# A change to a kernel

A Trainium2 kernel in raw Bass. Each change is traced through the code before it is run; then its result is given, and at the end why.

## The inputs

From the reference program:

~~~python
kernel_name = 'mk_adj_preln_d1_adj_r2_b2a7dd'
_drawn_inputs = setup_inputs
def setup_inputs(seed: int=0):
    np.random.seed(seed)
    _w = jnp.asarray
    def _rec_inputs():
        import jax
        import jax.numpy as jnp
        _gk = jax.random.key(seed)
        x = 7.22e-05 + 1 * jax.random.normal(jax.random.fold_in(_gk, 1), (4096, 512), jnp.float32)
        _a = jax.random.bernoulli(jax.random.fold_in(_gk, 2), 0.00195312, (4096, 4096))
        _a = jnp.logical_or(_a, jnp.swapaxes(_a, -1, -2))
        _a = jnp.logical_or(_a, jnp.eye(4096, dtype=bool))
        _af = _a.astype(jnp.float32)
        adj = _af
        return (x, adj)
    x, adj = _rec_inputs()
    def _L0_gnn_setup():
        import jax, jax.numpy as jnp
        import numpy as np
        N = 4096
        D = 512
        key = jax.random.key(seed)
        ks = jax.random.split(key, 13)
        w_scale = 1.0 / np.sqrt(D)
        inp = {'query': jax.random.normal(ks[0], (N, D), dtype=jnp.float32), 'key': jax.random.normal(ks[1], (N, D), dtype=jnp.float32), 'value': jax.random.normal(ks[2], (N, D), dtype=jnp.float32), 'adj_matrix': jax.random.randint(ks[3], (N, N), 0, 2).astype(jnp.float32), 'Wq': jax.random.normal(ks[4], (D, D), dtype=jnp.float32) * w_scale, 'bq': jax.random.normal(ks[5], (D,), dtype=jnp.float32) * 0.01, 'Wk': jax.random.normal(ks[6], (D, D), dtype=jnp.float32) * w_scale, 'bk': jax.random.normal(ks[7], (D,), dtype=jnp.float32) * 0.01, 'Wv': jax.random.normal(ks[8], (D, D), dtype=jnp.float32) * w_scale, 'bv': jax.random.normal(ks[9], (D,), dtype=jnp.float32) * 0.01, 'Wm': jax.random.normal(ks[10], (D, D), dtype=jnp.float32) * w_scale, 'bm': jax.random.normal(ks[11], (D,), dtype=jnp.float32) * 0.01}
        return inp
    _L0_gnn_all = _L0_gnn_setup()
    _L0_gnn_in = {k: v for k, v in _L0_gnn_all.items() if k in ('key', 'value', 'Wq', 'bq', 'Wk', 'bk', 'Wv', 'bv', 'Wm', 'bm')}
    del _L0_gnn_all
    return {'x': x, 'adj': adj, 'L0_gnn_key': _L0_gnn_in['key'], 'L0_gnn_value': _L0_gnn_in['value'], 'L0_gnn_Wq': _L0_gnn_in['Wq'], 'L0_gnn_bq': _L0_gnn_in['bq'], 'L0_gnn_Wk': _L0_gnn_in['Wk'], 'L0_gnn_bk': _L0_gnn_in['bk'], 'L0_gnn_Wv': _L0_gnn_in['Wv'], 'L0_gnn_bv': _L0_gnn_in['bv'], 'L0_gnn_Wm': _L0_gnn_in['Wm'], 'L0_gnn_bm': _L0_gnn_in['bm']}
def setup_inputs(seed=0):
    import zlib
    import numpy as np
    out = dict(_drawn_inputs(seed))
    spreads = {}
    factors = {'L0_gnn_bq': 64.0, 'L0_gnn_bk': 64.0, 'L0_gnn_bv': 6.089, 'L0_gnn_bm': 5.69}
    for name, (base, spread) in spreads.items():
        noise = np.random.default_rng([zlib.crc32(name.encode()), seed]).standard_normal(out[name].shape)
        drawn = base * np.exp(spread * noise) if base else spread * noise
        out[name] = jnp.asarray(drawn.astype(out[name].dtype))
    for name, factor in factors.items():
        out[name] = (out[name] * factor).astype(out[name].dtype)
    return out
~~~

## The kernel

This version passes the check below. Parts that the changes do not touch are left out, as marked.

~~~python
import concourse.bass as bass
from concourse import mybir
from contextlib import ExitStack
def adjacency_attention(nc, x, adj, key, value, Wq, bq, Wk, bk, Wv, bv, Wm, bm, out):
    fp32 = mybir.dt.float32
    fp16 = mybir.dt.float16
    bf16 = mybir.dt.bfloat16
    i32 = mybir.dt.int32
    ALU = mybir.AluOpType
    ACT = mybir.ActivationFunctionType
    X = mybir.AxisListType.X
    P = 128
    N, D = x.shape
    M = key.shape[0]
    ND = D // P
# ... lines 16 to 18 left out
    PAIRS = 4
# ... lines 20 to 26 left out
    OPS = 7
    HALF = D // 2
    EPS = 1e-5
    ROOT = float(N) ** 0.5
    TOP = 8192.0
# ... lines 32 to 42 left out
    with ctx:
        def sb(name, shape, dt=fp32):
            return ctx.enter_context(nc.sbuf_tensor(name, shape, dt))
        def sem(name):
            return ctx.enter_context(nc.semaphore(name))
# ... lines 48 to 62 left out
        xq = sb("xq", [P, 2, D])
        xr = sb("xr", [P, D])
        row = sb("row", [P, 2, D], fp16)
        ho = sb("ho", [P, 2, 2, ND, P], fp16)
        cs = sb("cs", [P, 4, HALF])
# ... lines 68 to 73 left out
        wmax = sb("wmax", [P, 4])
        gmax = sb("gmax", [1, 8])
        ast, bst = sb("ast", [P, 8]), sb("bst", [P, 8])
        kst = sb("kst", [P, 8])
# ... lines 78 to 102 left out
        Mb = [bank("M0"), bank("M1")]
        XB = bank("XB")
# ... lines 105 to 112 left out
        Wv_sb = vflat[:, 2048:4096].rearrange("p (k d) -> p k d", k=ND)
# ... lines 114 to 127 left out
        K_HOME = {1: zt, 2: [adjb[:, :, :].rearrange("p i n -> p (i n)"), qflat[:, 2048:4096]],
# ... lines 129 to 137 left out
        KT_BANKS = [O[1], Se, O[0], XB]
        KROUNDS = 2 * OPS * G
        a_scrap = qh[:, :, :, :].rearrange("p o h d -> p (o h d)").bitcast(bf16)[:, 0:2048]
        d_scrap = vhome.bitcast(bf16)
        vout = xr[:, :].bitcast(fp16).rearrange("p (h d) -> p h d", h=2)
        V_HOME = [zt[0], zt[1], oflat[:, 2048:4096], qflat[:, 2048:4096]]
        V_ROWS = [2, 3, 0, 1]
# ... lines 145 to 152 left out
        add_job(END, 1, ("Q", 3))
        for b in range(1, SB):
# ... lines 155 to 160 stand in the diff
        FIRST_THROUGH = 4
        IN_AT = {0: [6, 7]}
# ... lines 163 to 167 left out
        def out_block(n, i):
            if 0 <= n < UNITS and (n // PAIRS) % G == G - 1:
                return n // SPAN * BLK + 2 * (n % PAIRS) + i
            return None
        LAST = UNITS + 4
        AUX = [("prep", k) for k in range(FIRST_THROUGH)]
        for it in range(LAST):
# ... lines 175 to 179 left out
        A_PREP = {k: a for a, (w, k) in enumerate(AUX) if w == "prep"}
        A_OUT = {k: a for a, (w, k) in enumerate(AUX) if w == "out"}
# ... lines 182 to 184 left out
        w_in = [sem(f"w_in{k}") for k in range(ND)]
        m_in, wv_in, bm_in, b_in = sem("m_in"), sem("wv_in"), sem("bm_in"), sem("b_in")
        kt_in = [[sem(f"kt_in{g}_{h}") for h in range(2)] for g in range(G)]
        vt_in = [sem(f"vt_in{n}") for n in range(4)]
        x_in = [sem(f"x_in{s}") for s in range(2)]
        x2_in = [sem(f"x2_in{k}") for k in range(2)]
        stored = [sem(f"stored{s}") for s in range(2)]
        adj_in = [sem(f"adj_in{i}") for i in range(2)]
        pT_in = [sem(f"pT_in{k}") for k in range(4)]
        k_in = [sem(f"k_in{o}") for o in range(OPS)]
        kd_out = [sem(f"kd_out{o}") for o in range(OPS)]
        v_in = [sem(f"v_in{s}") for s in range(VS)]
# ... lines 197 to 203 stand in the diff
        start_mm, start_hi, start_act, start_dve = sem("start_mm"), sem("start_hi"), sem("start_act"), sem("start_dve")
        w_rows = sem("w_rows")
        ksq_a, ksq_d, vsq, kv_out = sem("ksq_a"), sem("ksq_d"), sem("vsq"), sem("kv_out")
        part_max, gm_flat, gm_max, gm_root, gm_all = (sem("part_max"), sem("gm_flat"), sem("gm_max"),
                                                      sem("gm_root"), sem("gm_all"))
        a_small, b_small, k_small, v_small = sem("a_small"), sem("b_small"), sem("k_small"), sem("v_small")
        ounit_ready, gmw, corrd = sem("ounit_ready"), sem("gmw"), sem("corrd")
        v0_hi, v0_lo, v_hi, v_lo = sem("v0_hi"), sem("v0_lo"), sem("v_hi"), sem("v_lo")
        bn_ready, stats_ready, rstd_step, rstd_ready = sem("bn_ready"), sem("stats_ready"), sem("rstd_step"), sem("rstd_ready")
        relu_seen = sem("relu_seen")
        xn_ready, row_hi, h_lo, o_lo, dotted = sem("xn_ready"), sem("row_hi"), sem("h_lo"), sem("o_lo"), sem("dotted")
        proj, m_free = sem("proj"), sem("m_free")
        q_max, q_chain, u_chain, q_scaled = sem("q_max"), sem("q_chain"), sem("u_chain"), sem("q_scaled")
        comb, j_hi, j_lo_p = sem("comb"), sem("j_hi"), sem("j_lo_p")
        prod, pv = sem("prod"), sem("pv")
        snap, cadd, masked, absd, dropd, maxd, nbd = (sem("snap"), sem("cadd"), sem("masked"), sem("absd"),
                                                      sem("dropd"), sem("maxd"), sem("nbd"))
        expd, p_hi, p_lo, lsumd, oacc, rcpd, xr_ready, res = (sem("expd"), sem("p_hi"), sem("p_lo"), sem("lsumd"),
                                                              sem("oacc"), sem("rcpd"), sem("xr_ready"), sem("res"))
        def wait(eng, s, v):
            if v > 0:
                eng.wait_ge(s, v)
        def prod_n(n, p):
            return OPS * n + ORDER.index(p) + 1
        def v_turn(q):
# ... lines 229 to 234 stand in the diff
            return (n // PAIRS) % G
        def blk16(n, i):
            return (n // SPAN * BLK + 2 * (n % PAIRS) + i) % (2 * BLK)
        def blk8(n, i):
            return 2 * (n % PAIRS) + i
        block = ctx.enter_context(nc.Block())
        @block.sync
        def _(sp):
# ... lines 243 to 255 stand in the diff
                wait(sp, res, k - 1)
                sp.dma_start(vin[:, k % 2, :], x[k * P:(k + 1) * P, :]).then_inc(x2_in[k % 2], 16)
# ... lines 258 to 264 stand in the diff
                    if n == 0:
                        sp.wait_ge(start_mm, 15)
# ... lines 267 to 269 left out
            def job_send(n, h):
                job = JOBS[n]
                lo, hi = (0, 3) if h == 0 else (3, 7)
                wait(sp, j_lo_p, 3 * n + 2 + h)
                n0 = (job[1] // PAIRS - 1) * SPAN + 12 + job[1] % PAIRS
                wait(sp, prod, OPS * (n0 + 1))
                if n == 0:
                    sp.wait_ge(kt_mm, 2 * OPS)
                if 0 < n < PAIRS:
                    sp.wait_ge(kt_mm, KROUNDS)
                    sp.wait_ge(ksq_d, len(K_BY_DVE))
                sp.dma_start_transpose(qT[:, job[1] % PAIRS, lo:hi, :, :, :].rearrange("p o h c n -> p (o h c) n"),
                                       qh[:, lo:hi, :, :].rearrange("p o h d -> p (o h d)")).then_inc(j_out[h], 16)
# ... lines 283 to 286 left out
            def v_load(q):
# ... lines 288 to 290 left out
                if old >= 0:
                    phase, j = old // VC, old % VC
                    wait(sp, pv, 16 * (PAIRS * phase + PAIRS - 1) + VC + j + 1)
# ... lines 294 to 301 left out
            def store(k):
                wait(sp, res, k + 1)
# ... lines 304 to 348 stand in the diff
            for it in range(LAST):
                n, u, v = it, it - 1, it - 2
                p_T(it - 2, 1, 1)
                if it >= 2:
                    for k in IN_AT.get(it - 1, []):
                        prep_T(k)
                if out_block(it - 3, 0) is not None:
                    out_T(out_block(it - 3, 0))
                if it - 1 in EARLY:
                    job_send(EARLY[it - 1], 0)
                    job_send(EARLY[it - 1], 1)
                if it - 1 in END and it > 1:
                    job_send(END[it - 1], 0)
                    job_send(END[it - 1], 1)
# ... lines 363 to 408 left out
        def _(pool):
# ... lines 410 to 420 left out
            def rstd_of(k):
# ... lines 422 to 426 left out
                wait(pool, rstd_step, 2 * k + 2)
# ... lines 428 to 440 stand in the diff
                nc.gpsimd.tensor_tensor(cs[:, 1, :], cs[:, 0, :], x0a, ALU.subtract).then_inc(comb, 1)
                wait(pool, comb, 4 * n + 3)
                nc.gpsimd.tensor_tensor(cs[:, 3, :], x0b, cs[:, 1, :], ALU.subtract).then_inc(comb, 1)
            def key_combine(gi, j):
# ... lines 445 to 453 left out
                wait(pool, kt_mm, COMBO_FREE[gi][j])
                what = [(k1[:, :, 0:HALF], k0[:, :, 0:HALF]), (k1[:, :, HALF:D], k1[:, :, 0:HALF]),
                        (k1[:, :, HALF:D], cs_[0]), (k0[:, :, HALF:D], cs_[2])][j]
                if j >= 2:
                    pool.wait_ge(kc, 4 * gi + (1 if j == 2 else 3))
                nc.gpsimd.tensor_tensor(cs_[j], what[0], what[1], ALU.subtract).then_inc(kc, 1)
            def q_low(n):
# ... lines 461 to 463 left out
                nc.gpsimd.tensor_tensor(dst[:, 0:2, 1, :], x0.rearrange("p (o d) -> p o d", o=2), dst[:, 0:2, 0, :],
                                        ALU.subtract).then_inc(j_lo_p, 1)
                wait(pool, j_hi, 3 * n + 2)
                nc.gpsimd.tensor_tensor(dst[:, 2, 1, :], x1[:, HALF:D], dst[:, 2, 0, :], ALU.subtract).then_inc(j_lo_p, 1)
                wait(pool, j_hi, 3 * n + 3)
                nc.gpsimd.tensor_tensor(dst[:, 3:7, 1, :], cs[:, :, :], dst[:, 3:7, 0, :], ALU.subtract).then_inc(j_lo_p, 1)
# ... lines 470 to 476 left out
            def root_of(c, n):
                pool.wait_ge(gm_max, n)
                nc.gpsimd.tensor_tensor(gmax[0:1, c + 1:c + 2], gmax[0:1, c:c + 1], half[0:1, :], ALU.pow).then_inc(gm_root, 1)
# ... lines 480 to 489 left out
            h_low(2)
# ... lines 491 to 497 stand in the diff
            combine(0)
# ... lines 499 to 507 left out
            root_of(6, 4)
# ... lines 509 to 523 left out
            for it in range(2, LAST):
# ... lines 525 to 537 left out
                if it in V_LEVEL:
                    root_of(6, 4 + V_LEVEL[it])
# ... lines 540 to 544 left out
        def _(pe):
            def split_product(ps_, lhs, rhs, start, stop, onto=False):
                nc.tensor.matmul(ps_, lhs[0], rhs[0], start=start, stop=False, skip_group_check=onto)
# ... lines 548 to 554 stand in the diff
                        pe.wait_ge(m_free, k + 1)
                    else:
                        pe.wait_ge(res, k + 1)
                for f in range(ND):
                    last = split_product(Mb[a % 2][:, :], [ho[:, a % 2, h, f, :] for h in range(2)],
                                         [weights[:, h, f, :] for h in range(2)], f == 0, f == ND - 1)
                last.then_inc(proj, 1)
            def flat_max(c0, cols, n, bank=XB):
                pe.wait_ge(part_max, n)
                for c in range(cols):
                    last = nc.tensor.matmul(bank[0:1, c * P:(c + 1) * P], c0[:, c:c + 1], ident[:, :], start=True, stop=True)
                last.then_inc(gm_flat, 1)
            def spread_max(c, s, n, bank=XB):
                pe.wait_ge(s, n)
                nc.tensor.matmul(bank[:, 300:301], ones[0:1, :], gmax[0:1, c:c + 1], start=True, stop=True).then_inc(gm_all, 1)
# ... lines 570 to 595 left out
            def key_transposes(gi, at):
                g, o = G_ORDER[gi], K_OP[ORDER[at]]
                rows = K_HOME[g][1 if o == 2 else 0].rearrange("p (s d) -> p s d", s=4)
# ... lines 599 to 602 left out
                for c in range(2):
# ... lines 604 to 615 left out
                    last.then_inc(kt_mm, 1)
# ... lines 617 to 627 left out
            def b_product(s):
                if s == 0:
                    pe.wait_ge(wv_in, 16)
# ... lines 631 to 676 left out
            def values(n, c):
                i, j = c // VC, c % VC
                phase = n // PAIRS
# ... lines 680 to 685 left out
                if i == 0 and n % PAIRS == 0:
# ... lines 687 to 693 left out
                last.then_inc(pv, 1)
            pe.wait_ge(start_dve, ND)
# ... lines 696 to 720 stand in the diff
                for at, p in enumerate(ORDER):
                    if is_unit(n):
                        product(n, p)
                    for _ in range(AFTER[at]):
# ... lines 725 to 730 stand in the diff
                    if at == 6 and it == 0:
                        project(A_PREP[5], A_sb)
                    if at == 2 and it == 1:
                        out_bias()
                    if at == 4 and it == 1:
                        project(A_PREP[6], A_sb)
                    if at == 6 and it == 1:
                        project(A_PREP[7], A_sb)
                    if at == 5 and it in V_LEVEL:
                        l = V_LEVEL[it]
                        pe.wait_ge(v_small, 6 * l - 5)
                        flat_max(vmax[:, l:l + 1], 1, 4 + l)
                    if at == 1 and it - 1 in V_LEVEL:
                        spread_max(7, gm_root, 2 + V_LEVEL[it - 1])
                    if at == 2 and out_block(it - 3, 0) is not None:
                        project(A_OUT[out_block(it - 3, 0)], B_sb)
                    if at == 3 and it > 1:
                        for k in THROUGH_AT.get(it, []):
                            project(A_PREP[k], A_sb)
                    if at == 5 and out_block(it - 3, 1) is not None:
                        project(A_OUT[out_block(it - 3, 1)], B_sb)
        @block.scalar
        def _(act):
# ... lines 754 to 758 left out
            for k in range(ND):
                act.wait_ge(w_in[k], 32)
# ... lines 761 to 774 stand in the diff
                wait(act, q_chain, 4 * k + 4)
                nc.scalar.activation(qrow[:, k % BLK, :], qrow[:, k % BLK, :], ACT.Copy, scale=qst[:, k % BLK, 4:5])\
                    .then_inc(q_scaled, 1)
            def square_k(k):
                g, h = K_TILES[k]
                act.wait_ge(kt_in[g][h], 16)
                wait(act, ksq_a, K_BY_ACT.index(k))
                nc.scalar.activation(a_scrap, K_HOME[g][h], ACT.Square, accum_out=ksum[:, k:k + 1]).then_inc(ksq_a, 1)
            def square_v(n):
                act.wait_ge(vt_in[n], 16)
                if n < 2:
                    nc.scalar.activation(V_HOME[n], V_HOME[n], ACT.Square, accum_out=vsum[:, n:n + 1]).then_inc(vsq, 1)
                else:
                    act.wait_ge(vsq, n)
                    nc.scalar.activation(zt[0], V_HOME[n], ACT.Square, accum_out=vsum[:, n:n + 1]).then_inc(vsq, 1)
            def job_high(n):
# ... lines 791 to 797 left out
                nc.scalar.activation(qh[:, 2, 0, :], x1[:, HALF:D], ACT.Copy).then_inc(j_hi, 1)
                wait(act, j_out[1], 16 * n)
                act.wait_ge(comb, 4 * n + 4)
                nc.scalar.activation(qh[:, 3:7, 0, :], cs[:, :, :], ACT.Copy).then_inc(j_hi, 1)
            def key_high(gi, at):
                o = K_OP[ORDER[at]]
                wait(act, kd_out[o], 16 * gi)
                for c in range(2):
                    m = kt_round(gi, at, c)
                    act.wait_ge(kt_mm, m + 1)
                    nc.scalar.activation(Kb[:, o, :, 0, c, :], KT_BANKS[m % 4][:, :].rearrange("p (s n) -> p s n", s=4),
                                         ACT.Copy, scale=kst[:, 4:5]).then_inc(kt_hi, 1)
            def b_high(s):
                act.wait_ge(start_mm, 11 + s)
                act.wait_ge(b_small, 5)
# ... lines 813 to 822 stand in the diff
                nc.scalar.activation(A_sb[:, 0, s, :], A_BANKS[s][:, :], ACT.Copy, scale=ast[:, 4:5]).then_inc(start_hi, 1)
            act.wait_ge(start_mm, 6)
            act.wait_ge(a_small, 6)
            nc.scalar.activation(qbias[:, :], XB[:, :], ACT.Copy, scale=ast[:, 6:7]).then_inc(w_rows, 1)
            square_k(2)
            relu(2)
            relu(3)
# ... lines 830 to 837 stand in the diff
            act.wait_ge(k_small, 5)
            def adj_load(n, i):
                if is_unit(n):
                    wait(act, masked, 2 * (n - 1) + i + 1)
                    b = n // SPAN * BLK + 2 * (n % PAIRS) + i
                    act.dma_start(adjb[:, i, :], adj[b * P:(b + 1) * P, group(n) * GW:(group(n) + 1) * GW])\
                        .then_inc(adj_in[i], 16)
            vq = value.rearrange("(q t p) d -> q p t d", t=2, p=P)
# ... lines 846 to 848 left out
            def look(k):
                act.wait_ge(look_in, 16 * (k + 1))
                rows = kin[:, :, :].rearrange("p t d -> p (t d)")
                nc.scalar.activation(rows, rows, ACT.Square, accum_out=vsum[:, 4 + k:5 + k]).then_inc(vsq, 1)
            vv = value.rearrange("(c p) d -> c p d", p=P)
# ... lines 854 to 894 left out
            def absolute(n, i):
# ... lines 896 to 898 left out
                wait(act, maxd, 2 * n + i)
# ... lines 900 to 906 stand in the diff
                act.wait_ge(vin_in[c % 2], 16 * ((c - VC) // 2 + 1))
                wait(act, vd_out, 16 * (c - VC))
                nc.scalar.activation(vout[:, 0, :], vin[:, c % 2, :], ACT.Copy, scale=vst[v_level(c)][:, 4:5]).then_inc(v_hi, 1)
# ... lines 910 to 930 stand in the diff
                    if gi == 3 and at == 5:
                        q_scale(3)
# ... lines 933 to 936 left out
            for t in range(2):
                nc.scalar.activation(Vb[:, 4 * t:4 * t + 4, 0, :], V_HOME[2 + t].rearrange("p (j d) -> p j d", j=4),
# ... lines 939 to 1021 left out
        def _(dve):
            def ln_stats(k):
                s = k % 2
                dve.wait_ge(x_in[s], 16 * (k // 2 + 1))
                nc.vector.bn_stats(bn[:, s, :], xq[:, s, :]).then_inc(bn_ready, 1)
# ... lines 1027 to 1033 left out
            def dot(k):
                dve.wait_ge(h_lo, k + 1)
                dve.wait_ge(w_rows, 1)
                wait(dve, u_chain, 2 * (k - BLK) + 2)
                nc.vector.tensor_tensor_reduce(out=xq[:, k % 2, :], in0=xq[:, k % 2, :], in1=wrow[:, :], scale=1.0,
                                               scalar=cst[:, 0:1], op0=ALU.mult, op1=ALU.add,
                                               accum_out=cvec[:, k % BLK, 2:3]).then_inc(dotted, 1)
            def evict_q(k):
                a, kk = A_PREP[k], k % BLK
                dve.wait_ge(proj, a + 1)
                if k < BLK:
                    dve.wait_ge(w_rows, 2)
                    if k >= PAIRS:
                        dve.wait_ge(v0_lo, 2)
                else:
                    dve.wait_ge(j_lo_p, 3 * ((k - BLK) // 2 + 1))
                nc.vector.tensor_tensor(qrow[:, kk, :], Mb[a % 2][:, :], qbias[:, :], ALU.add).then_inc(m_free, 1)
                dve.wait_ge(m_free, k + 1)
                nc.vector.tensor_reduce(qst[:, kk, 0:1], qrow[:, kk, :], X, ALU.max, apply_absolute_value=True).then_inc(q_max, 1)
                dve.wait_ge(q_max, k + 1)
                nc.vector.tensor_scalar(qst[:, kk, 1:2], qst[:, kk, 0:1], ast[:, 7:8], None, ALU.max).then_inc(q_chain, 1)
                dve.wait_ge(q_chain, 4 * k + 1)
                nc.vector.tensor_scalar(qst[:, kk, 2:3].bitcast(i32), qst[:, kk, 1:2].bitcast(i32), EXPONENT, None,
                                        ALU.bitwise_and).then_inc(q_chain, 1)
                dve.wait_ge(q_chain, 4 * k + 2)
                nc.vector.reciprocal(qst[:, kk, 3:4], qst[:, kk, 2:3]).then_inc(q_chain, 1)
                dve.wait_ge(q_chain, 4 * k + 3)
                nc.vector.tensor_scalar(qst[:, kk, 4:5], qst[:, kk, 3:4], TOPQ, None, ALU.mult).then_inc(q_chain, 1)
# ... lines 1062 to 1069 left out
            def scale_of(st, chain, src, least, top, unit_of, base=0):
                nc.vector.tensor_scalar(st[:, 0:1], src, least, None, ALU.max).then_inc(chain, 1)
                dve.wait_ge(chain, base + 1)
                nc.vector.tensor_scalar(st[:, 2:3].bitcast(i32), st[:, 0:1].bitcast(i32), EXPONENT, None,
                                        ALU.bitwise_and).then_inc(chain, 1)
                dve.wait_ge(chain, base + 2)
                nc.vector.reciprocal(st[:, 3:4], st[:, 2:3]).then_inc(chain, 1)
                nc.vector.tensor_scalar(st[:, 5:6], st[:, 2:3], unit_of, None, ALU.mult).then_inc(chain, 1)
                dve.wait_ge(chain, base + 4)
                nc.vector.tensor_scalar(st[:, 4:5], st[:, 3:4], top, None, ALU.mult).then_inc(chain, 1)
                nc.vector.tensor_scalar(st[:, 6:7], st[:, 3:4], 1.0 / unit_of, None, ALU.mult).then_inc(chain, 1)
            def largest(at, weights):
                for m, w in enumerate(weights):
                    last = nc.vector.tensor_reduce(wmax[:, at + m:at + m + 1], w.rearrange("p k d -> p (k d)"), X,
                                                   ALU.max, apply_absolute_value=True)
                last.then_inc(part_max, 1)
            def widest(c, n, cols, bank=XB):
                dve.wait_ge(gm_flat, n)
                return nc.vector.tensor_reduce(gmax[0:1, c:c + cols], bank[0:1, 0:cols * P].rearrange("p (c n) -> p c n", c=cols), X, ALU.max)
# ... lines 1089 to 1097 left out
            normalise(0)
            normalise(1)
# ... lines 1100 to 1107 stand in the diff
            dve.wait_ge(gm_all, 1)
            scale_of(ast, a_small, XB[:, 300:301], 2.0 ** -40, 2 * TOP / D, D / (2 * TOP) / HS)
# ... lines 1110 to 1115 stand in the diff
                                               op0=ALU.mult, op1=ALU.subtract).then_inc(start_dve, 1)
            def square_k(k):
                g, h = K_TILES[k]
                dve.wait_ge(kt_in[g][h], 16)
                wait(dve, ksq_d, K_BY_DVE.index(k))
                nc.vector.tensor_tensor_reduce(out=d_scrap, in0=K_HOME[g][h], in1=K_HOME[g][h], scale=1.0, scalar=0.0, op0=ALU.mult,
                                               op1=ALU.add, accum_out=ksum[:, k:k + 1]).then_inc(ksq_d, 1)
            def b_low(s):
                dve.wait_ge(start_hi, ND + s + 1)
                nc.vector.scalar_tensor_tensor(out=B_sb[:, 1, s, :], in0=(Sb, Sc)[s % 2][:, :], scalar=bst[:, 4:5], in1=B_sb[:, 0, s, :],
                                               op0=ALU.mult, op1=ALU.subtract).then_inc(start_dve, 1)
            def key_low(gi, at):
                o = K_OP[ORDER[at]]
                for c in range(2):
                    m = kt_round(gi, at, c)
                    dve.wait_ge(kt_hi, m + 1)
                    nc.vector.scalar_tensor_tensor(out=Kb[:, o, :, 1, c, :],
                                                   in0=KT_BANKS[m % 4][:, :].rearrange("p (s n) -> p s n", s=4),
                                                   scalar=kst[:, 4:5], in1=Kb[:, o, :, 0, c, :],
                                                   op0=ALU.mult, op1=ALU.subtract).then_inc(kt_lo, 1)
            def scale_b():
                dve.wait_ge(m_in, 16)
                nc.vector.tensor_reduce(wmax[:, 2:3], Wm_sb.rearrange("p k d -> p (k d)"), X, ALU.max, apply_absolute_value=True)
# ... lines 1139 to 1167 stand in the diff
                dve.wait_ge(start_mm, 15)
                dve.wait_ge(bm_in, 16)
# ... lines 1170 to 1174 left out
            def value_widest(l):
                widest(6, 4 + l, 1, Mb[0] if l == 0 else XB).then_inc(gm_max, 1)
            def value_units(l):
                dve.wait_ge(gm_all, 4 + l)
                scale_of(vst[l], v_small, (Mb[0] if l == 0 else XB)[:, 300:301], 2.0 ** -40 if l == 0 else vst[l - 1][:, 0:1], 2 * TOP, 1.0 / (2 * TOP), 6 * l)
                dve.wait_ge(v_small, 6 * l + 6)
                if l > 0:
                    nc.vector.tensor_tensor(vratio[:, l - 1:l], vst[l][:, 3:4], vst[l - 1][:, 2:3], ALU.mult).then_inc(ounit_ready, 1)
                if l == 2:
                    dve.wait_ge(b_small, 6)
                    nc.vector.tensor_tensor(ounit[:, :], vst[l][:, 5:6], bst[:, 5:6], ALU.mult).then_inc(ounit_ready, 1)
            def value_low(c):
                dve.wait_ge(v_hi, c - VC + 1)
                nc.vector.scalar_tensor_tensor(out=vout[:, 1, :], in0=vin[:, c % 2, :], scalar=vst[v_level(c)][:, 4:5], in1=vout[:, 0, :],
                                               op0=ALU.mult, op1=ALU.subtract).then_inc(v_lo, 1)
# ... lines 1190 to 1234 left out
            def collect(n, i):
# ... lines 1236 to 1244 left out
                else:
                    if g >= 2:
                        dve.wait_ge(corrd, 2 * (n // SPAN * 2 * PAIRS + n % SPAN - 2 * PAIRS) + i + 1)
# ... lines 1248 to 1251 left out
                if k is not None:
                    dve.wait_ge(lsumd, 2 * (n - PAIRS * (n // SPAN + 1)) + i + 1)
# ... lines 1254 to 1256 left out
            def o_low(k):
                dve.wait_ge(row_hi, A_OUT[k] + 1)
                nc.vector.scalar_tensor_tensor(out=row[:, 1, :], in0=Oacc[:, k % BLK, :], scalar=rcp[:, k % 2, 1:2], in1=row[:, 0, :],
                                               op0=ALU.mult, op1=ALU.subtract).then_inc(o_lo, 1)
            def residual(k):
                a = A_OUT[k]
# ... lines 1263 to 1266 left out
                nc.vector.scalar_tensor_tensor(out=Oacc[:, k % BLK, :], in0=Mb[a % 2][:, :], scalar=ounit[:, :], in1=vin[:, k % 2, :],
                                               op0=ALU.mult, op1=ALU.add).then_inc(res, 1)
# ... lines 1269 to 1276 stand in the diff
                        dve.wait_ge(k_small, 7)
                        units(0)
# ... lines 1279 to 1284 left out
                    if gi == 2 and at == 1:
                        normalise(5)
# ... lines 1287 to 1298 stand in the diff
                dve.wait_ge(v0_hi, t + 1)
                nc.vector.scalar_tensor_tensor(out=Vb[:, 4 * t:4 * t + 4, 1, :], in0=V_HOME[2 + t].rearrange("p (j d) -> p j d", j=4),
                                               scalar=vst[0][:, 4:5], in1=Vb[:, 4 * t:4 * t + 4, 0, :],
                                               op0=ALU.mult, op1=ALU.subtract).then_inc(v0_lo, 1)
# ... lines 1303 to 1307 left out
            dot(5)
            ln_stats(6)
            ln_stats(7)
            evict_q(4)
# ... lines 1312 to 1314 left out
            evict_q(5)
# ... lines 1316 to 1402 left out
~~~

## The check

Each version is built for the chip and then run in the instruction-level simulator with its race detector on. The run must end, and the outputs must be finite and agree with the reference within bounds. A version can fail by a data race, a semaphore race, a deadlock, NaN or inf, wrong values, a read of memory that it has not written, or a refusal by the build. The simulator fills memory that was never written with NaN and refuses most reads of bytes that still belong to an earlier tile.

## Change 1, to the kernel above

~~~diff
--- before.py
+++ after.py
@@ -155,6 +155,10 @@
             for r in range(PAIRS):
                 add_job(EARLY, SPAN * (b - 1) + 13 + r, ("Q", b * PAIRS + r))
         JOB_AT = {job: n for n, job in enumerate(JOBS)}
+        def row_of(k):
+            if k in (1, 3):
+                return cs[:, 0:2, :].rearrange("p a d -> p (a d)").bitcast(fp16).rearrange("p (h d) -> p h d", h=2)
+            return row[:, :, :]
         def job_rows(n):
             kk = (2 * JOBS[n][1]) % BLK
             return qrow[:, kk, :], qrow[:, kk + 1, :]
@@ -197,7 +201,7 @@
         vd0_out, vd_out = sem("vd0_out"), sem("vd_out")
         vin_in = [sem(f"vin_in{k}") for k in range(2)]
         look_in = sem("look_in")
-        ho_in = sem("ho_in")
+        ho_in = [sem(f"ho_in{s}") for s in range(2)]
         j_out = [sem(f"j_out{h}") for h in range(2)]
         kt_mm, kt_hi, kt_lo, kc = sem("kt_mm"), sem("kt_hi"), sem("kt_lo"), sem("kc")
         ident_ready, reps_ready = sem("ident_ready"), sem("reps_ready")
@@ -229,6 +233,9 @@
             return sum(1 for k in range(VC, q + 1) if k % VS == q % VS)
         def kt_round(gi, at, c):
             return 2 * OPS * gi + 2 * at + c
+        def ho_landed(eng, a):
+            if a >= 0:
+                eng.wait_ge(ho_in[a % 2], 16 * (a // 2 + 1))
         def is_unit(n):
             return 0 <= n < UNITS
         def group(n):
@@ -243,13 +250,13 @@
             def x_load(k):
                 wait(sp, dotted, k - 1)
                 sp.dma_start(xq[:, k % 2, :], x[k * P:(k + 1) * P, :]).then_inc(x_in[k % 2], 16)
-            def row_T(a):
+            def row_T(a, rows):
                 sp.dma_start_transpose(ho[:, a % 2, :, :, :].rearrange("p h s n -> p (h s) n"),
-                                       row[:, :, :].rearrange("p h d -> p (h d)")).then_inc(ho_in, 16)
+                                       rows.rearrange("p h d -> p (h d)")).then_inc(ho_in[a % 2], 16)
             def prep_T(k):
                 wait(sp, h_lo, k + 1)
                 wait(sp, proj, A_PREP[k] - 1)
-                row_T(A_PREP[k])
+                row_T(A_PREP[k], row_of(k))
             def x2_load(k):
                 if k < 2:
                     sp.wait_ge(v_lo, (G - 1) * VC)
@@ -258,7 +265,7 @@
             def out_T(k):
                 wait(sp, o_lo, k + 1)
                 wait(sp, proj, A_OUT[k] - 1)
-                row_T(A_OUT[k])
+                row_T(A_OUT[k], row[:, :, :])
             def p_T(n, i, t):
                 if is_unit(n):
                     wait(sp, p_lo, 2 * n + i + 1)
@@ -304,45 +311,35 @@
                 wait(sp, stored[k % 2], 16 * (k // 2))
                 sp.dma_start(out[k * P:(k + 1) * P, :], Oacc[:, k % BLK, :]).then_inc(stored[k % 2], 16)
             kt = key.rearrange("(g h j p) d -> g h p j d", p=P, j=4, h=2)
-            vt = value.rearrange("(g j p) d -> g p j d", p=P, j=4)
             def k_tile(k):
                 g, h = K_TILES[k]
                 sp.dma_start(K_HOME[g][h].rearrange("p (j d) -> p j d", j=4), kt[g, h, :, :, :]).then_inc(kt_in[g][h], 16)
-            def v_tile(n):
-                sp.wait_ge(kt_mm, 2 * OPS if n < 2 else 4 * OPS)
-                sp.dma_start(V_HOME[n].rearrange("p (j d) -> p j d", j=4), vt[V_ROWS[n], :, :, :]).then_inc(vt_in[n], 16)
             x_load(0)
             x_load(1)
             wqv, wkv = [w.rearrange("(p k) d -> p k d", k=ND) for w in (Wq, Wk)]
             for k in range(ND):
                 sp.dma_start(Wq_sb[:, k, :], wqv[:, k, :]).then_inc(w_in[k], 16)
                 sp.dma_start(Wk_sb[:, k, :], wkv[:, k, :]).then_inc(w_in[k], 16)
-            k_tile(1)
-            k_tile(3)
             prep_T(0)
             prep_T(1)
+            k_tile(3)
             x_load(2)
             x_load(3)
             sp.dma_start(Wm_sb, Wm.rearrange("(k p) d -> p k d", p=P)).then_inc(m_in, 16)
+            k_tile(5)
+            k_tile(6)
+            k_tile(7)
             sp.dma_start(Wv_sb, Wv.rearrange("(p k) d -> p k d", k=ND)).then_inc(wv_in, 16)
-            k_tile(5)
-            k_tile(7)
             prep_T(2)
             prep_T(3)
             for at in range(OPS):
                 k_store(0, at)
-                if at == 3:
-                    x_load(4)
-                    x_load(5)
-            v_tile(0)
-            v_tile(1)
+            x_load(4)
+            x_load(5)
             for at in range(OPS):
                 k_store(1, at)
-                if at == 3:
-                    job_send(0, 0)
-                    job_send(0, 1)
-            v_tile(2)
-            v_tile(3)
+            job_send(0, 0)
+            job_send(0, 1)
             for at in range(OPS):
                 k_store(2, at)
             prep_T(4)
@@ -428,13 +425,15 @@
                 nc.gpsimd.tensor_tensor(rstd[:, s, 2:3], rstd[:, s, 1:2], hscale[:, :], ALU.mult).then_inc(rstd_ready, 1)
             def h_low(k):
                 wait(pool, row_hi, A_PREP[k] + 1)
-                nc.gpsimd.tensor_tensor(row[:, 1, :], xq[:, k % 2, :], row[:, 0, :], ALU.subtract).then_inc(h_lo, 1)
+                nc.gpsimd.tensor_tensor(row_of(k)[:, 1, :], xq[:, k % 2, :], row_of(k)[:, 0, :], ALU.subtract).then_inc(h_lo, 1)
             def combine(n):
                 job = JOBS[n]
                 x0, x1 = job_rows(n)
                 x0a, x0b, x1a, x1b = x0[:, 0:HALF], x0[:, HALF:D], x1[:, 0:HALF], x1[:, HALF:D]
                 wait(pool, j_lo_p, 3 * n)
                 wait(pool, q_scaled, 2 * job[1] + 2)
+                if n == 0:
+                    ho_landed(pool, 3)
                 nc.gpsimd.tensor_tensor(cs[:, 0, :], x1a, x1b, ALU.add).then_inc(comb, 1)
                 nc.gpsimd.tensor_tensor(cs[:, 2, :], x0a, x1a, ALU.subtract).then_inc(comb, 1)
                 wait(pool, comb, 4 * n + 1)
@@ -491,7 +490,7 @@
             h_low(3)
             key_combine(1, 0)
             key_combine(1, 1)
-            root_of(4, 3)
+            root_of(4, 2)
             key_combine(1, 2)
             key_combine(1, 3)
             key_combine(2, 0)
@@ -548,7 +547,7 @@
                 nc.tensor.matmul(ps_, lhs[0], rhs[1], start=False, stop=False, skip_group_check=onto)
                 return nc.tensor.matmul(ps_, lhs[1], rhs[0], start=False, stop=stop, skip_group_check=onto)
             def project(a, weights):
-                wait(pe, ho_in, 16 * (a + 1))
+                ho_landed(pe, a)
                 if a >= 2:
                     what, k = AUX[a - 2]
                     if what == "prep":
@@ -696,25 +695,26 @@
             project(0, A_sb)
             pe.wait_ge(w_rows, 2)
             project(1, A_sb)
-            flat_max(wmax[:, 2:4], 2, 2)
-            spread_max(3, gm_max, 2)
             for k in range(ND):
                 weight_transposes(k)
-            pe.wait_ge(b_small, 1)
-            flat_max(kst[:, 0:1], 1, 3)
+            flat_max(kst[:, 0:1], 1, 2)
             spread_max(5, gm_root, 1)
             for gi in range(G):
                 for at in range(OPS):
                     key_transposes(gi, at)
-                    if at == 3:
+                    if at == 4:
                         b_product(gi)
+                    if gi == 0 and at == 4:
+                        pe.wait_ge(m_free, 1)
+                        flat_max(wmax[:, 2:4], 2, 3, Mb[0])
+                    if gi == 0 and at == 5:
+                        spread_max(3, gm_max, 3, Mb[0])
                     if gi > 1 and at == 1:
+                        pe.wait_ge(b_small, 1)
                         project(gi, A_sb)
-                    if gi == 3 and at == 4:
+                    if gi == 3 and at == 6:
                         pe.wait_ge(m_free, 3)
                         flat_max(vmax[:, 0:1], 1, 4, Mb[0])
-                    if gi == 3 and at == 6:
-                        spread_max(7, gm_root, 2, Mb[0])
             for it in range(LAST):
                 n, v = it, it - 2
                 c = 0
@@ -725,6 +725,8 @@
                         if is_unit(v):
                             values(v, c)
                         c += 1
+                    if at == 0 and it == 0:
+                        spread_max(7, gm_root, 2, Mb[0])
                     if at == 4 and it == 0:
                         pe.wait_ge(v_small, 1)
                         project(A_PREP[4], A_sb)
@@ -761,14 +763,16 @@
             def k_tile(k):
                 g, h = K_TILES[k]
                 act.dma_start(K_HOME[g][h].rearrange("p (j d) -> p j d", j=4), kt[g, h, :, :, :]).then_inc(kt_in[g][h], 16)
-            k_tile(0)
-            k_tile(2)
-            k_tile(4)
-            k_tile(6)
+            for k in (0, 1, 2, 4):
+                k_tile(k)
+            vt = value.rearrange("(g j p) d -> g p j d", p=P, j=4)
+            def v_tile(n):
+                act.wait_ge(kt_mm, 2 * OPS if n < 2 else 4 * OPS)
+                act.dma_start(V_HOME[n].rearrange("p (j d) -> p j d", j=4), vt[V_ROWS[n], :, :, :]).then_inc(vt_in[n], 16)
             def relu(k):
                 wait(act, xn_ready, k + 1)
-                wait(act, ho_in, 16 * A_PREP[k])
-                nc.scalar.activation(row[:, 0, :], xq[:, k % 2, :], ACT.Relu).then_inc(relu_seen, 1)
+                ho_landed(act, A_PREP[k] - (1 if k >= PAIRS else 2))
+                nc.scalar.activation(row_of(k)[:, 0, :], xq[:, k % 2, :], ACT.Relu).then_inc(relu_seen, 1)
                 act.wait_ge(relu_seen, k + 1)
                 nc.scalar.activation(xq[:, k % 2, :], xq[:, k % 2, :], ACT.Relu).then_inc(row_hi, 1)
             def q_scale(k):
@@ -813,10 +817,10 @@
                 nc.scalar.activation(B_sb[:, 0, s, :], (Sb, Sc)[s % 2][:, :], ACT.Copy, scale=bst[:, 4:5]).then_inc(start_hi, 1)
             relu(0)
             relu(1)
+            square_k(0)
             act.wait_ge(start_mm, 1)
             nc.scalar.activation(wrow[:, :], O[1][:, :], ACT.Copy, scale=1.0 / (ROOT * HS))
             nc.scalar.activation(cst[:, :], Mb[1][:, 0:1], ACT.Copy, scale=1.0 / ROOT).then_inc(w_rows, 1)
-            square_k(0)
             act.wait_ge(a_small, 5)
             for s in range(ND):
                 act.wait_ge(start_mm, 2 + s)
@@ -830,8 +834,6 @@
             square_k(4)
             square_k(6)
             square_k(7)
-            q_scale(0)
-            q_scale(1)
             for k in range(ND):
                 act.wait_ge(start_mm, 7 + k)
                 nc.scalar.activation(WmT[:, k, :], (Sb, Sc)[k % 2][:, :], ACT.Copy).then_inc(start_act, 1)
@@ -900,7 +902,7 @@
                 nc.scalar.activation(drop[:, :], Zb[:, n % 2, i, :], ACT.Abs).then_inc(absd, 1)
             def o_high(k):
                 act.wait_ge(rcpd, 2 * k + 2)
-                wait(act, ho_in, 16 * A_OUT[k])
+                ho_landed(act, A_OUT[k] - 1)
                 nc.scalar.activation(row[:, 0, :], Oacc[:, k % BLK, :], ACT.Copy, scale=rcp[:, k % 2, 1:2]).then_inc(row_hi, 1)
             def value_high(c):
                 act.wait_ge(v_small, 6 * v_level(c) + 5)
@@ -910,21 +912,27 @@
             for gi in range(G):
                 for at in range(OPS):
                     key_high(gi, at)
-                    if at == 4:
+                    if at == 5:
                         b_high(gi)
+                    if gi == 0 and at in (3, 4):
+                        q_scale(at - 3)
                     if gi == 1 and at == 2:
                         job_high(0)
-                    if gi == 1 and at == 6:
+                    if gi in (1, 2) and at == 0:
+                        v_tile(2 * gi - 2)
+                        v_tile(2 * gi - 1)
+                    if gi == 2 and at == 1:
                         square_v(0)
-                    if gi == 2 and at == 1:
+                    if gi == 2 and at == 3:
+                        square_v(1)
+                    if gi == 2 and at == 5:
+                        q_scale(2)
+                    if gi == 3 and at == 0:
                         adj_load(0, 0)
                         adj_load(0, 1)
-                        square_v(1)
-                    if gi == 2 and at == 3:
+                    if gi == 3 and at == 1:
                         square_v(2)
-                    if gi == 2 and at == 5:
-                        q_scale(2)
-                    if gi == 2 and at == 6:
+                    if gi == 3 and at == 3:
                         square_v(3)
                     if gi == 3 and at == 4:
                         relu(4)
@@ -1100,8 +1108,6 @@
             for k in range(ND):
                 dve.wait_ge(w_in[k], 32)
             largest(0, (Wq_sb, Wk_sb))
-            dot(0)
-            dot(1)
             widest(0, 1, 2).then_inc(gmw, 1)
             dve.wait_ge(gmw, 1)
             nc.vector.tensor_tensor(gmax[0:1, 2:3], gmax[0:1, 0:1], gmax[0:1, 1:2], ALU.mult).then_inc(gm_max, 1)
@@ -1110,6 +1116,8 @@
             dve.wait_ge(a_small, 6)
             nc.vector.tensor_scalar(ast[:, 7:8], ast[:, 6:7], 2.0 ** -20, None, ALU.mult).then_inc(a_small, 1)
             dve.wait_ge(a_small, 7)
+            dot(0)
+            dot(1)
             for s in range(ND):
                 dve.wait_ge(start_hi, s + 1)
                 nc.vector.scalar_tensor_tensor(out=A_sb[:, 1, s, :], in0=A_BANKS[s][:, :], scalar=ast[:, 4:5], in1=A_sb[:, 0, s, :],
@@ -1139,29 +1147,23 @@
                 dve.wait_ge(wv_in, 16)
                 nc.vector.tensor_reduce(wmax[:, 3:4], Wv_sb.rearrange("p k d -> p (k d)"), X, ALU.max,
                                         apply_absolute_value=True).then_inc(part_max, 1)
-                dve.wait_ge(gm_max, 1)
-                widest(0, 2, 2).then_inc(gmw, 1)
+                widest(0, 3, 2, Mb[0]).then_inc(gmw, 1)
                 dve.wait_ge(gmw, 2)
                 nc.vector.tensor_tensor(gmax[0:1, 3:4], gmax[0:1, 0:1], gmax[0:1, 1:2], ALU.mult).then_inc(gm_max, 1)
-                dve.wait_ge(gm_all, 2)
-                scale_of(bst, b_small, XB[:, 300:301], 2.0 ** -40, 2 * TOP / D, D / (2 * TOP))
+                dve.wait_ge(gm_all, 3)
+                scale_of(bst, b_small, Mb[0][:, 300:301], 2.0 ** -40, 2 * TOP / D, D / (2 * TOP))
+            square_k(1)
             ln_stats(2)
             ln_stats(3)
             normalise(2)
             normalise(3)
-            square_k(1)
             square_k(3)
-            evict_q(0)
-            evict_q(1)
-            scale_b()
-            dot(2)
-            dot(3)
             square_k(5)
             dve.wait_ge(ksq_a, len(K_BY_ACT))
             dve.wait_ge(ksq_d, len(K_BY_DVE))
             nc.vector.tensor_reduce(kst[:, 0:1], ksum[:, :], X, ALU.max).then_inc(part_max, 1)
-            widest(4, 3, 1).then_inc(gm_max, 1)
-            dve.wait_ge(gm_all, 3)
+            widest(4, 2, 1).then_inc(gm_max, 1)
+            dve.wait_ge(gm_all, 2)
             scale_of(kst, k_small, XB[:, 300:301], 2.0 ** -40, TOPQ, 1.0 / (TOPQ * TOPQ * ROOT))
             dve.wait_ge(k_small, 6)
             def bias_out():
@@ -1269,8 +1271,16 @@
             for gi in range(G):
                 for at in range(OPS):
                     key_low(gi, at)
-                    if at == 4:
+                    if at == 5:
                         b_low(gi)
+                    if gi == 0 and at == 1:
+                        evict_q(0)
+                    if gi == 0 and at == 2:
+                        evict_q(1)
+                    if gi == 0 and at == 3:
+                        scale_b()
+                    if gi == 0 and at in (4, 5):
+                        dot(at - 2)
                     if gi == 0 and at == 5:
                         nc.vector.tensor_tensor(kq[:, 0:1], kst[:, 5:6], ast[:, 5:6], ALU.mult)
                         nc.vector.tensor_tensor(kq[:, 1:2], kst[:, 6:7], ast[:, 6:7], ALU.mult).then_inc(k_small, 1)
@@ -1287,12 +1297,11 @@
                     if gi > 1 and at == 3:
                         evict_q(gi)
                         units(gi)
-                    if gi == 3 and at == 2:
+                    if gi == 3 and at == 4:
                         value_scale(0)
-                    if gi == 3 and at == 5:
+                    if gi == 3 and at == 6:
                         value_widest(0)
-                    if gi == 3 and at == 6:
-                        value_units(0)
+            value_units(0)
             add_up(0, 2, 0, 0, 1)
             dot(4)
             for t in range(2):
~~~

### Trace

1. The hunks, in order.
- `row_of(k)`: preps 1 and 3 stage in `cs[:, 0:2, :]` viewed as fp16, the others in `row`.
- `ho_in` becomes two semaphores by parity; `ho_landed` waits for `16 * (a // 2 + 1)`.
- `row_T`, `prep_T` and `out_T` take the source rows.
- SP: key tiles are reordered, `v_tile` leaves, and `x_load(4)`, `x_load(5)` and `job_send(0, *)` come later.
- Pool: `h_low` uses `row_of`, `combine(0)` gains a wait, and `root_of(4, 2)` replaces `root_of(4, 3)`.
- PE: the key maximum becomes number 2 and the B maximum number 3, in `Mb[0]`, inside the key loop. `b_product` moves to at 4. The value maximum goes to gi 3 at 6 and its spread to it 0.
- Act: key tiles 0, 1, 2, 4, the `v_tile` loads, new `relu` and `o_high` waits, `square_k(0)` earlier, and later `square_v`, `q_scale`, `b_high` and `adj_load`.
- DVE: `dot`, `evict_q`, `scale_b`, `b_low`, `value_scale`, `value_widest` and `value_units` move.

2. Size of the alias. `cs` is [128, 4, 256] fp32. Two slots hold 512 fp32, or 1024 fp16, viewed as (2, 512). The bytes are adjacent, so the merge and bitcast are sound. The transpose source is [128, 1024] of 2-byte elements, the same as `row`.

3. Are the parity counts exact? Transfers a = 0, 2, 4 bring `ho_in[0]` to 16, 32, 48, and a = 1, 3 bring `ho_in[1]` to 16, 32. Could a and a+2 be in flight on one semaphore? `wait(sp, proj, A_PREP[k] - 1)` for a+2 needs `proj` of a+1, so `project(a)` has finished, and that one began with `ho_landed(pe, a)`. No overlap is possible. The Trainium skill warns about two DMAs sharing one semaphore; here that case is excluded. The same wait frees `ho[:, a % 2]`.

4. Is a staging buffer reused while a transpose still reads it?
- `relu(2)` waits for a=0 (`row`), and `relu(3)` for a=1 (`cs`).
- `relu(4)` waits for a=3 only, yet `row` was last read by a=2. Completion is not FIFO on a queue, by the Trainium skill's DMA page, so this trace does not rest on a=3. Act, however, ran `q_scale(2)` at gi 2 at 5. It waits for `q_chain` 12, made by `evict_q(2)`, which waits for `proj` 3, and `project(2)` waited for a=2. That is before `relu(4)` at gi 3 at 4, so it is closed.
- From a=5 on each writer waits for a-1, and the writer of a-1 had waited for a-2. The last `o_high` follows the same chain.

5. Does anyone else write `cs` too early? `combine(0)` writes `cs[:, 0, :]`; `ho_landed(pool, 3)` waits for `ho_in[1]` ≥ 32. The a=1 transfer is covered too. `cs_` in `key_combine` is set in lines left out, but its four targets each have four rows of HALF, more than `cs` holds in total.

6. Start order. `x_load(2)` waits for `dotted` 1. `dot(0)` now follows `a_small` 7 and needs `w_rows` 1 and `h_lo` 1. Act reaches `w_rows` after `square_k(0)`, whose tile Act issued itself. The DVE chain to `a_small` needs `gm_flat` 1 and `gm_all` 1, neither shown to need a dot. `square_k(1)` has its tile from Act, and 3 from SP before `x_load(2)`. Tiles 5, 6 and 7 follow `x_load(3)`, after `dotted` 2. No cycle shows.

7. Renumbered maxima. `part_max`: weights 1, `kst` 2, `scale_b` 3, values 4. `gm_flat` and `gm_all` follow 1, 2, 3, 4. `gm_max`: A 1, key 2, B 3, value 4. `root_of(4, 2)` gives `gm_root` 1 and `root_of(6, 4)` gives 2. All users agree: `widest(4, 2, 1)`, `widest(0, 3, 2, Mb[0])`, `spread_max(3, gm_max, 3, Mb[0])`. The dropped `dve.wait_ge(gm_max, 1)` is implied by DVE's earlier `gm_all` 1, since that spread waited for it.

8. Bank `Mb[0]`. `project(0)` fills it and `evict_q(0)` at at 1 reads it, giving `m_free` 1, which PE awaits before `flat_max`. DVE reads after `gm_flat` 3; the spread comes after `gm_max` 3; `scale_of` reads column 300 in its first instruction, giving `b_small` 1. PE waits for that before `project(2)`. For values: `m_free` 3, `flat_max`, `widest`, spread, then `v_small` 1 before `project(A_PREP[4])`. No bank collision. `XB` for the key maximum comes after `w_rows` 2, when Act has read it.

9. Loop gi 0, checked for a cycle. DVE stops in `scale_b` after `key_low(0, 3)`, so `kt_lo` is 8. PE round 8 and 9 reuse banks 0 and 1, last used by rounds 4 and 5, already lowered. `b_product(0)` needs `wv_in` and the `WmT` copies, which Act makes before its loop. Then `flat_max` gets `part_max` 3. PE rounds 10 and 11 reuse the banks of rounds 6 and 7, also lowered, and the spread follows. Act's `q_scale(0)` and `q_scale(1)` need `q_chain` 4 and 8, made at DVE at 1 and 2. `b_high(0)` at 5 needs `b_small` 5, available; `b_low(0)` then follows.

10. `weight_transposes` no longer follows `part_max` of `scale_b`, which had waited for `m_in`. Whether it has its own wait is in lines left out; `b_product` does wait for `wv_in` itself. Nothing printed shows a fault. Likewise the place of `Wm_sb`, now read at gi 0 at 3, is not printed.

11. Values. `v_tile(0)` and `(1)` keep `kt_mm` 14, and 2 and 3 keep 28, so the zt, oflat and qflat homes stay guarded as before. Act has already waited for larger counts, 16 and 30. `square_v(3)` at gi 3 at 3 feeds `value_scale(0)` at 4. `adj_load(0, *)` now starts later, at gi 3.

12. Tail cycle? DVE's `value_widest(0)` needs PE's `flat_max` after `key_transposes(3, 6)`. `value_units(0)` needs the spread after `product(0, ORDER[0])`. All key lows precede it in DVE order, and values for v = -2 are not run. Pool's `root_of(6, 4)` would be a cycle if, for example, a `key_combine(3, j)` stood after it; lines 509 to 523 are left out, and nothing shown puts any such step there.

13. SP delays. `x_load(4)` and `(5)` need `dotted` 3 and 4, made at gi 0 at 4 and 5. `k_store(1, *)`, which `key_high(2, *)` needs through `kd_out`, stands before `job_send(0, *)`. `k_store(2, *)` waits behind the job, whose `j_lo_p` comes from Act's gi 1 at 2 and Pool, with no need of gi 3. The place of `ln_stats(4)` is left out; `normalise(5)` stands at gi 2 at 1, late enough.

14. Forecast. No fault follows from the printed lines. The riskiest new access is `relu(4)` writing `row` with only a=3 awaited, closed by `q_scale(2)` through `evict_q(2)` and `project(2)`; next is `combine(0)` over `cs`, closed by `ho_landed(pool, 3)`. Remaining risk sits in hidden orderings around `Wm_sb` and Pool's tail. A pass is forecast.

Verdict before the run: it passes the check (chance of passing: 77 in 100).

### Result

The version passed the check.

## Why change 1 passed

A near version failed with a semaphore race:

~~~text
SemaphoreRace: PE (I-2744) waits for semaphore $161 ho_in >= 16, which can be met by SP (I-63) (incremented it to 16) and also by SP (I-65) (incremented it to 32): on hardware the wait may pass after either.
~~~

From that version to this one (the hunks that bear on the fault; 12 others are left out):

~~~diff
--- before.py
+++ after.py
@@ -202,5 +202,5 @@
         vin_in = [sem(f"vin_in{k}") for k in range(2)]
         look_in = sem("look_in")
-        ho_in = sem("ho_in")
+        ho_in = [sem(f"ho_in{s}") for s in range(2)]
         j_out = [sem(f"j_out{h}") for h in range(2)]
         kt_mm, kt_hi, kt_lo, kc = sem("kt_mm"), sem("kt_hi"), sem("kt_lo"), sem("kc")
@@ -234,4 +234,7 @@
         def kt_round(gi, at, c):
             return 2 * OPS * gi + 2 * at + c
+        def ho_landed(eng, a):
+            if a >= 0:
+                eng.wait_ge(ho_in[a % 2], 16 * (a // 2 + 1))
         def is_unit(n):
             return 0 <= n < UNITS
@@ -250,5 +253,5 @@
             def row_T(a, rows):
                 sp.dma_start_transpose(ho[:, a % 2, :, :, :].rearrange("p h s n -> p (h s) n"),
-                                       rows.rearrange("p h d -> p (h d)")).then_inc(ho_in, 16)
+                                       rows.rearrange("p h d -> p (h d)")).then_inc(ho_in[a % 2], 16)
             def prep_T(k):
                 wait(sp, h_lo, k + 1)
@@ -439,5 +434,5 @@
                 wait(pool, q_scaled, 2 * job[1] + 2)
                 if n == 0:
-                    pool.wait_ge(ho_in, 16 * PAIRS)
+                    ho_landed(pool, 3)
                 nc.gpsimd.tensor_tensor(cs[:, 0, :], x1a, x1b, ALU.add).then_inc(comb, 1)
                 nc.gpsimd.tensor_tensor(cs[:, 2, :], x0a, x1a, ALU.subtract).then_inc(comb, 1)
@@ -553,5 +548,5 @@
                 return nc.tensor.matmul(ps_, lhs[1], rhs[0], start=False, stop=stop, skip_group_check=onto)
             def project(a, weights):
-                wait(pe, ho_in, 16 * (a + 1))
+                ho_landed(pe, a)
                 if a >= 2:
                     what, k = AUX[a - 2]
@@ -766,11 +764,13 @@
                 g, h = K_TILES[k]
                 act.dma_start(K_HOME[g][h].rearrange("p (j d) -> p j d", j=4), kt[g, h, :, :, :]).then_inc(kt_in[g][h], 16)
-            k_tile(0)
-            k_tile(2)
-            k_tile(4)
-            k_tile(6)
+            for k in (0, 1, 2, 4):
+                k_tile(k)
+            vt = value.rearrange("(g j p) d -> g p j d", p=P, j=4)
+            def v_tile(n):
+                act.wait_ge(kt_mm, 2 * OPS if n < 2 else 4 * OPS)
+                act.dma_start(V_HOME[n].rearrange("p (j d) -> p j d", j=4), vt[V_ROWS[n], :, :, :]).then_inc(vt_in[n], 16)
             def relu(k):
                 wait(act, xn_ready, k + 1)
-                wait(act, ho_in, 16 * (A_PREP[k] if k >= PAIRS else k - 1))
+                ho_landed(act, A_PREP[k] - (1 if k >= PAIRS else 2))
                 nc.scalar.activation(row_of(k)[:, 0, :], xq[:, k % 2, :], ACT.Relu).then_inc(relu_seen, 1)
                 act.wait_ge(relu_seen, k + 1)
@@ -903,5 +903,5 @@
             def o_high(k):
                 act.wait_ge(rcpd, 2 * k + 2)
-                wait(act, ho_in, 16 * A_OUT[k])
+                ho_landed(act, A_OUT[k] - 1)
                 nc.scalar.activation(row[:, 0, :], Oacc[:, k % BLK, :], ACT.Copy, scale=rcp[:, k % 2, 1:2]).then_inc(row_hi, 1)
             def value_high(c):
~~~

What had to be kept right is two row transposes in flight. In the kernel before the change `relu(1)` waited for `ho_in` 16 before writing `row`, and `prep_T(1)` needs `h_lo` 2, so transfer 1 was issued only after transfer 0 had landed. With prep 1 staged in `cs`, that wait goes: `ho_landed(act, A_PREP[1] - 2)` does nothing, and `wait(sp, proj, 0)` holds nothing back. Transfers 0 and 1 can now overlap.

What keeps this right is `.then_inc(ho_in[a % 2], 16)`, paired with `ho_landed`. `project(0)` waits on `ho_in[0]` for 16 and `project(1)` on `ho_in[1]` for 16. The next increment of `ho_in[0]`, transfer 2, needs `proj` 1, which follows `project(0)`'s wait; every later same-parity pair is ordered likewise.

The near version had the relaxed relu wait and one `ho_in`. Its message says PE's wait for 16 can be met by SP I-63, which brings `ho_in` to 16, or by SP I-65, which brings it to 32. Only `row_T` increments `ho_in`, and SP issues `prep_T(0)` and then `prep_T(1)` first, so these are transfers 0 and 1. The deciding rule is the message's: a wait must not be satisfiable by different unordered increments. The Trainium skill's DMA page supports it: engines finish independently, so two DMAs sharing a semaphore can fill a count before the first has landed.

On a chip. No chip run of this version is shown, and a pass in the simulator leaves that open.

The trace in hindsight. The forecast was right. Step 3 decided it: parity counts plus the `proj` wait exclude same-semaphore overlap. It did not state that transfers 0 and 1 can now overlap, the reason for the split. Step 5 is false if read per target: "each have four rows of HALF, more than `cs` holds in total". Four rows of 256 are 1024 values, exactly what `cs` holds; only the four targets together, 4096, exceed it. Whether any target lies in `cs` is not printed. Steps 7 (the A spread's wait), 10, 12 and 13 rest partly on left-out lines. The pass settles, for the simulator, the doubts about `Wm_sb`, `weight_transposes` and Pool's tail.

To carry over. When a second staging buffer removes the wait that kept two DMAs apart, check whether they still share a completion semaphore. If they do, give each in-flight slot its own and verify that the next increment on it follows the earlier wait or the increments which that wait counted.
